# A change to a kernel

A Trainium2 kernel in raw Bass for eight cores. Each change is traced through the code before it is run; then its result is given, and at the end why.

## The inputs

From the reference program:

~~~python
kernel_name = 'mk_seq_postln_d1_jaxref_2048_e02376'
def setup_inputs(seed: int = 0):
    np.random.seed(seed)
    _w = jnp.asarray
    def _L0_attn_setup():
        import jax, jax.numpy as jnp
        import numpy as np
        D_MODEL = 2048
        NUM_HEADS = 16
        HEAD_DIM = D_MODEL // NUM_HEADS
        LAYER_IDX = 0
        NUM_LAYERS = 13
        REINIT_LAMBDA = 0.8
        def _heads(t, B, S):
            return t.reshape(B, S, NUM_HEADS, HEAD_DIM).transpose(0, 2, 1, 3)
        key = jax.random.key(seed)
        ks = jax.random.split(key, 8)
        B, S = (2, 2048)
        x = jax.random.normal(ks[0], (B, S, D_MODEL), dtype=jnp.float32)
        init = 1.0 / np.sqrt(D_MODEL)
        def w(k):
            return jax.random.uniform(k, (D_MODEL, D_MODEL), dtype=jnp.float32, minval=-init, maxval=init)
        lam_init = REINIT_LAMBDA * ((LAYER_IDX + 1) / NUM_LAYERS)
        return {'x': x, 'q1_w': w(ks[1]), 'k1_w': w(ks[2]), 'q2_w': w(ks[3]), 'k2_w': w(ks[4]), 'v_w': w(ks[5]), 'o_w': w(ks[6]), 'lambda_param': jnp.full((NUM_HEADS,), lam_init, dtype=jnp.float32)}
    _L0_attn_in = _L0_attn_setup()
    def _L0_ffn_setup():
        import jax, jax.numpy as jnp
        import numpy as np
        EPS = 1e-07
        def per_token_quant_int8(x, eps=EPS):
            absmax = jnp.max(jnp.abs(x), axis=-1, keepdims=True)
            scale = jnp.maximum(absmax, eps) / 127.0
            q = jnp.clip(jnp.round(x / scale), -128, 127).astype(jnp.int8)
            return (q, scale)
        key = jax.random.key(seed)
        k1, k2, k3, k4 = jax.random.split(key, 4)
        B, S, IN, OUT = (4, 4096, 2048, 2048)
        x = jax.random.normal(k1, (B, S, IN), dtype=jnp.float32)
        weight = jax.random.randint(k2, (OUT, IN), -127, 128, dtype=jnp.int32).astype(jnp.int8)
        w_scale = jax.random.uniform(k3, (OUT, 1), dtype=jnp.float32) * 0.01 + 0.0001
        bias = jax.random.normal(k4, (OUT,), dtype=jnp.float32)
        return {'x': x, 'weight': weight, 'w_scale': w_scale, 'bias': bias}
    _L0_ffn_in = _L0_ffn_setup()
    _d = {
        "L0_attn_x": _L0_attn_in["x"],
        "L0_attn_q1_w": _L0_attn_in["q1_w"],
        "L0_attn_k1_w": _L0_attn_in["k1_w"],
        "L0_attn_q2_w": _L0_attn_in["q2_w"],
        "L0_attn_k2_w": _L0_attn_in["k2_w"],
        "L0_attn_v_w": _L0_attn_in["v_w"],
        "L0_attn_o_w": _L0_attn_in["o_w"],
        "L0_attn_lambda_param": _L0_attn_in["lambda_param"],
        "L0_ffn_weight": _L0_ffn_in["weight"],
        "L0_ffn_w_scale": _L0_ffn_in["w_scale"],
        "L0_ffn_bias": _L0_ffn_in["bias"],
    }
    _x0 = _d["L0_attn_x"]
    _d["L0_attn_x"] = jax.random.normal(jax.random.fold_in(jax.random.key(seed), 1), (8, 2048, 2048), dtype=_x0.dtype)
    del _x0
    return _d
~~~

## The kernel

This version passes the check below. Parts that the changes do not touch are left out, as marked.

~~~python
from contextlib import ExitStack
import numpy as np
import concourse.bass as bass
import concourse.mybir as mybir
from concourse.bass_utils import run_bass_kernel_spmd
F32 = mybir.dt.float32
BF16 = mybir.dt.bfloat16
F16 = mybir.dt.float16
I8 = mybir.dt.int8
AX = mybir.AxisListType.X
OP = mybir.AluOpType
AF = mybir.ActivationFunctionType
D = 2048
S = 2048
H = 16
NC_ = 16
NT = 16
NB = 4
NM = 5
GPH = NB * NM
NSTEP = H * NT
WSLOTS = 7
PVLAG = 8
NPC = 4
PCH = NC_ // NPC
NPRE = 3
HC = H - 1
FILL = (0, 8, 8, 8, 3, 12, 12, 12, 3, 8, 12, 12, 3, 12, 12, 12)
TB_MAJOR = (0, H - 1)
INV_SQRT_HD = 1.0 / np.sqrt(128.0)
MAGIC = 12582912.0
LN_EPS = 1e-5
Q_EPS = 1e-7
INV_D = 1.0 / 2048.0
INV127 = 1.0 / 127.0
def group_of(h, grp):
    if h in TB_MAJOR:
        return grp // NM, grp % NM
    return grp % NB, grp // NB
def group_at(h, tb, m):
    return GPH * h + (tb * NM + m if h in TB_MAJOR else m * NB + tb)
def fill_units():
    units, g = [], 0
    for i in range(NPRE):
        for qr in range(4):
            units.append([(i, qr, g, c) for c in range(HC if i == 0 else H)])
            g += 1
    head = units[0][:12] + units[1][:12] + units[0][12:] + units[1][12:]
    return head + [u for grp in units[2:] for u in grp]
FUNITS = fill_units()
NFG = 4 * NPRE
FREST = sum(FILL)
FMID = (FREST + len(FUNITS)) // 2
def first_moment(i):
    if i <= NPRE:
        return i + 1
    return 6 if i == NPRE + 1 else 2 * i - 1
def first_col(i):
    return 4 if 1 <= i < NPRE else 0
def last_moment(i):
    if i < 2:
        return 5 + 2 * i
    return min(2 * i + 4, i + NT + 1)
def fill_span(qt):
    return sum(FILL[:qt]), sum(FILL[:qt + 1])
def fill_groups(lo, hi):
    return [u[2] for u in FUNITS[lo:hi] if u[3] == (HC if u[0] == 0 else H) - 1]
def build_program():
    nc = bass.Bass("TRN2", target_bir_lowering=False)
    xt_d = nc.dram_tensor("xT", [NB, 128, NC_ * 512], F32, kind="ExternalInput").ap()
    x_d = nc.dram_tensor("x", [NT, 4, 128, 512], F32, kind="ExternalInput").ap()
    w_d = nc.dram_tensor("wqkv", [H * NM, NPC, 128, PCH * 128], F32, kind="ExternalInput").ap()
    wo_d = nc.dram_tensor("wo", [NC_, 4, 128, 512], F32, kind="ExternalInput").ap()
    wf_d = nc.dram_tensor("wffn", [NC_, 4, 128, 512], I8, kind="ExternalInput").ap()
    wob_d = nc.dram_tensor("wob", [NC_, 4, 128, 512], BF16).ap()
    wsb_d = nc.dram_tensor("wsb", [128, D], F32, kind="ExternalInput").ap()
    bb_d = nc.dram_tensor("bb", [128, D], F32, kind="ExternalInput").ap()
    lam_d = nc.dram_tensor("lam", [128, H], F32, kind="ExternalInput").ap()
    out_d = nc.dram_tensor("out", [S, D], F32, kind="ExternalOutput").ap()
    osc_d = nc.dram_tensor("osc", [NT, HC, 128, 128], BF16).ap()
    with ExitStack() as top:
        E = top.enter_context
        def sems(*names):
            return [E(nc.semaphore(n)) for n in names]
# ... lines 85 to 87 left out
        sPJ, sEV, sS, sEXP, sST, sD, sPV, sOE, sVT = sems(
            "sPJ", "sEV", "sS", "sEXP", "sST", "sD", "sPV", "sOE", "sVT")
# ... lines 90 to 95 left out
        sOC = [sOC0, sOC1]
        sPU, sPX, sOF0, sOF1 = sems("sPU", "sPX", "sOF0", "sOF1")
        sOF = [sOF0, sOF1]
        sXI = sems("sXI0", "sXI1", "sXI2", "sXI3")
        sXJ = sems("sXJ0", "sXJ1", "sXJ2", "sXJ3")
        sOS = sems("sOS0", "sOS1", "sOS2", "sOS3")
        sTQ = sems("sTQ0", "sTQ1")
        sA, sF, sZ, sSQ, sQ, sZ2, sVC, sNF, sNL, sRN, sGC, sFE = sems(
            "sA", "sF", "sZ", "sSQ", "sQ", "sZ2", "sVC", "sNF", "sNL", "sRN", "sGC", "sFE")
        scale_all = E(nc.sbuf_tensor("scale_all", [128, NT], F32))
        o15 = E(nc.sbuf_tensor("o15", [128, S], BF16))
        xw = E(nc.sbuf_tensor("xw", [128, NC_ * S], BF16))
        psS = [E(nc.psum_tensor("psS0", [128, 1024], F32)), E(nc.psum_tensor("psS1", [128, 1024], F32))]
        psP = E(nc.psum_tensor("psP", [128, 1024], F32))
        psO = E(nc.psum_tensor("psO", [128, 1024], F32))
        blk = E(nc.Block())
        with ExitStack() as pc:
            C = pc.enter_context
            xr = [C(nc.sbuf_tensor(f"xr{i}", [128, D], F32)) for i in range(2)]
            oc = C(nc.sbuf_tensor("oc", [128, 2 * HC * 128], BF16))
            xr.append(C(nc.sbuf_tensor("xr2", [128, D], F32)))
            wf = C(nc.sbuf_tensor("wf", [128, NC_ * D], BF16))
            xr.append(C(nc.sbuf_tensor("xr3", [128, D], F32)))
            wsb = C(nc.sbuf_tensor("wsb_sb", [128, D], F32))
            bb = C(nc.sbuf_tensor("bb_sb", [128, D], F32))
            qb = C(nc.sbuf_tensor("qb", [128, D], BF16))
            tf = C(nc.sbuf_tensor("tf", [128, 1024], F32))
            qt_ = [C(nc.sbuf_tensor("qT0", [128, NC_, 128], BF16))]
            f16 = C(nc.sbuf_tensor("f16", [128, 1024], F16))
            qt_.append(C(nc.sbuf_tensor("qT1", [128, NC_, 128], BF16)))
            dump = C(nc.sbuf_tensor("dump", [128, 1024], BF16))
            st = C(nc.sbuf_tensor("st", [128, 16], F32))
            stp = C(nc.sbuf_tensor("stp", [128, 4 * NPRE], F32))
            mv = C(nc.sbuf_tensor("mv", [128, 4], F32))
            lv = C(nc.sbuf_tensor("lv", [128, 16], F32))
        with ExitStack() as pa:
            A = pa.enter_context
            wr = A(nc.sbuf_tensor("wr", [128, WSLOTS * 2048], BF16))
            qk = [A(nc.sbuf_tensor("qk0", [128, 4 * S], BF16))]
            vt = A(nc.sbuf_tensor("vt", [128, 2 * S], BF16))
            vv = [A(nc.sbuf_tensor("vv0", [128, NT, 128], BF16))]
            p1 = A(nc.sbuf_tensor("p1", [128, 4 * S], BF16))
            p2 = A(nc.sbuf_tensor("p2", [128, 3 * S], BF16))
            dt = [A(nc.sbuf_tensor("dt0", [128, NT, 512], BF16)), A(nc.sbuf_tensor("dt1", [128, NT, 512], BF16))]
            qk.append(A(nc.sbuf_tensor("qk1", [128, 4 * S], BF16)))
            vv.append(A(nc.sbuf_tensor("vv1", [128, NT, 128], BF16)))
            ot = A(nc.sbuf_tensor("ot", [128, 1024], BF16))
            lam_sb = A(nc.sbuf_tensor("lam_sb", [128, H], F32))
            neglam = A(nc.sbuf_tensor("neglam", [128, H], F32))
            acc = A(nc.sbuf_tensor("acc", [128, 16], F32))
            ss = A(nc.sbuf_tensor("ss", [128, 4], F32))
            rr = A(nc.sbuf_tensor("rr", [128, 4], F32))
            gg = A(nc.sbuf_tensor("gg", [128, 2], F32))
            def add_fill(ve, g):
                i, qr = g // 4, g % 4
                ve.wait_ge(sPU, g + 1)
                if qr == 0:
                    ve.wait_ge(sXI[i], 16)
                z = xr[i][:, qr * 512:(qr + 1) * 512]
                ve.scalar_tensor_tensor(z, psP[:, (g % 2) * 512:(g % 2) * 512 + 512], 1.0, z, OP.mult, OP.add,
                                        accum_out=stp[:, g:g + 1]).then_inc(sPX, 1)
            banks = [psP[:, 0:512], psP[:, 512:1024], psO[:, 0:512], psO[:, 512:1024],
                     psS[0][:, 0:512], psS[0][:, 512:1024], psS[1][:, 0:512], psS[1][:, 512:1024]]
            def vturned(h):
                return 16 * (NB + h)
            def wcount(i):
                return 16 * (i // WSLOTS + (0 if i % WSLOTS < NM else 1))
            def dest(h, tb, m):
                if m == 0:
                    return vt[:, (h % 2) * S + tb * 512:(h % 2) * S + (tb + 1) * 512]
                return qk[h % 2][:, (m - 1) * S + tb * 512:(m - 1) * S + (tb + 1) * 512]
            @blk.gpsimd
            def _(g):
                def wload(i):
                    g.dma_start(
                        out=wr[:, (i % WSLOTS) * 2048:(i % WSLOTS + 1) * 2048].rearrange("p (q t) -> p q t", q=NPC),
                        in_=w_d[i].rearrange("q p t -> p q t")).then_inc(sW[i % WSLOTS], 16)
                def xpiece(tb, p):
                    w = PCH * 512
                    g.dma_start(out=xw[:, tb * 8192 + p * w:tb * 8192 + (p + 1) * w],
                                in_=xt_d[tb][:, p * w:(p + 1) * w]).then_inc(sX[tb][p], 16)
                def wpiece(i, p):
                    w = PCH * 128
                    g.dma_start(out=wr[:, i * 2048 + p * w:i * 2048 + (p + 1) * w],
                                in_=w_d[i, p]).then_inc(sX[0][p], 16)
                for n in range(NB * NPC):
                    tb, p = n // NPC, n % NPC
                    if tb >= 1:
                        ob, op = (n - 3) // NPC, (n - 3) % NPC
                        g.wait_ge(sX[ob][op], 16 * (NM + 1) if ob == 0 else 16)
                    xpiece(tb, p)
                    if tb == 0:
                        for i in range(NM):
                            wpiece(i, p)
                wload(5)
                wload(6)
                for i in range(WSLOTS, H * NM):
                    old = i - WSLOTS
                    freed = group_at(old // NM, NB - 1, old % NM) + 1
                    g.wait_ge(sPJ, max(freed, GPH + 2 * old) if old < 2 * WSLOTS else freed)
                    if wcount(i) > 16:
                        g.wait_ge(sW[i % WSLOTS], wcount(i) - 16)
                    wload(i)
                    if i % 4 == 0 and i >= 16:
                        g.dma_start(out=wob_d[i // 4 - 4], in_=wo_d[i // 4 - 4]).then_inc(sWC, 16)
            @blk.sync
            def _(sy):
                sy.dma_start(out=lam_sb[:], in_=lam_d).then_inc(sLAM, 16)
                def vtrans(h, tb, n):
                    sy.wait_ge(sEV, group_at(h, tb + n - 1, 0) + 1)
                    if tb == 0:
                        if h >= 2:
                            sy.wait_ge(sPV, NB * (h - 1))
                        if h >= 1:
                            sy.wait_ge(sVT, vturned(h - 1))
                    sy.dma_start_transpose(out=vv[h % 2][:, 4 * tb:4 * (tb + n), :],
                                           in_=vt[:, (h % 2) * S + tb * 512:(h % 2) * S + (tb + n) * 512]
                                           ).then_inc(sVT, 16)
                def dtrans(s):
                    b, j = s // 4, s % 4
                    sy.wait_ge(sD, s + 1)
                    if b >= 1:
                        sy.wait_ge(sDT[j], 16 * b)
                    if b >= 2:
                        sy.wait_ge(sPV, b - 1)
                    sy.dma_start_transpose(
                        out=dt[b % 2][:, :, j * 128:(j + 1) * 128],
                        in_=p1[:, j * S:(j + 1) * S]).then_inc(sDT[j], 16)
                def owrite(b):
                    h, qb = b // 4, b % 4
                    sy.wait_ge(sOE, b + 1)
                    if b >= 2:
                        sy.wait_ge(sOW[b % 2], 16 * (b // 2))
                    sy.dma_start(
                        out=osc_d[qb * 4:qb * 4 + 4, h].rearrange("j p t -> p j t"),
                        in_=ot[:, (b % 2) * 512:(b % 2) * 512 + 512].rearrange("p (j t) -> p j t", j=4),
                    ).then_inc(sOW[b % 2], 16)
                def vstep(h):
                    return max((group_at(h, NB - 1, 0) - GPH * h + 1) * NC_ // 20, PVLAG - 3)
                for tb in range(NB):
                    vtrans(0, tb, 1)
                for s in range(NSTEP):
                    dtrans(s)
                    if s // NT + 1 < H and s % NT == vstep(s // NT + 1):
                        vtrans(s // NT + 1, 0, NB)
                    if s % 4 == 3 and s >= PVLAG + 1 and (s - PVLAG - 1) // 4 < NB * HC:
                        owrite((s - PVLAG - 1) // 4)
            @blk.tensor
            def _(te):
                def proj_first(tb, p, m):
                    g = tb * NM + m
                    if m == 0:
                        if tb == 0 and p == 0:
                            te.wait_ge(sX[0][1], 16 * (NM + 1))
                        te.wait_ge(sX[tb][p], 16 * (NM + 1) if tb == 0 else 16)
                    if p == 0 and g >= 8:
                        te.wait_ge(sEV, g - 7)
# ... lines 253 to 256 left out
                    if p == NPC - 1:
                        mm.then_inc(sPJ, 1)
                def proj(h, u):
                    grp, c = u // NC_, u % NC_
# ... lines 261 to 273 left out
                def score(s, j):
# ... lines 275 to 282 left out
                    for n in range(2):
                        k0 = (2 * a + 1) * S + half * 1024 + n * 512
                        mm = te.matmul(psS[k % 2][:, n * 512:(n + 1) * 512], q,
                                       qk[h % 2][:, k0:k0 + 512], start=True, stop=True)
                    mm.then_inc(sS, 1)
                def pv(b, kt):
                    h = b // 4
                    if kt == 0:
                        for j in range(4):
                            te.wait_ge(sDT[j], 16 * (b + 1))
                        te.wait_ge(sVT, vturned(h))
                        if b >= 2:
                            te.wait_ge(sOE, b - 1)
# ... lines 296 to 298 left out
                    if kt == NT - 1:
                        mm.then_inc(sPV, 1)
                for tb in range(NB):
                    for p in range(NPC):
                        for m in range(NM):
                            proj_first(tb, p, m)
                def fill(n):
                    i, qr, g, c = FUNITS[n]
                    if c == 0:
                        if g % 4 == 0:
                            te.wait_ge(sOF[i % 2], 16 * (i // 2 + 1))
                        te.wait_ge(sEV, GPH * H)
                        if g >= 2:
                            te.wait_ge(sPX, g - 1)
                    if g == 0 and c % 4 == 0:
                        te.wait_ge(sWO[c // 4], 64)
                    if c == HC:
                        te.wait_ge(sOE, NB * HC + 1)
                        lhs = o15[:, i * 128:(i + 1) * 128]
                    else:
                        lhs = oc[:, (i % 2) * HC * 128 + c * 128:(i % 2) * HC * 128 + (c + 1) * 128]
                    last = c == (HC if i == 0 else H) - 1
                    mm = te.matmul(psP[:, (g % 2) * 512:(g % 2) * 512 + 512], lhs,
                                   xw[:, c * D + qr * 512:c * D + (qr + 1) * 512], start=(c == 0), stop=last)
# ... lines 323 to 342 left out
                for half in range(2):
                    te.wait_ge(sEXP, 4 * NSTEP - 1 + half)
                    te.wait_ge(sOE, NB * HC + 1)
                    for n in range(2):
                        mm = te.matmul(psS[half][:, n * 512:(n + 1) * 512], o15[:, 0:128],
                                       xw[:, HC * D + half * 1024 + n * 512:HC * D + half * 1024 + (n + 1) * 512],
                                       start=True, stop=True)
                    mm.then_inc(sA, 1)
                for u in range(FMID, len(FUNITS)):
                    fill(u)
# ... lines 353 to 355 left out
            def _(sc):
                def oevac(b):
                    sc.wait_ge(sPV, b + 1)
                    if 2 <= b < NB * HC:
                        sc.wait_ge(sOW[b % 2], 16 * (b // 2))
                    sc.copy(ot[:, (b % 2) * 512:(b % 2) * 512 + 512] if b < NB * HC
                            else o15[:, (b % NB) * 512:(b % NB) * 512 + 512],
                            psO[:, (b % 2) * 512:(b % 2) * 512 + 512]).then_inc(sOE, 1)
                for s in range(NSTEP):
                    for j in range(4):
                        k = 4 * s + j
                        a, half = j // 2, j % 2
                        if j == 0 and s >= 4:
                            sc.wait_ge(sDT[s % 4], 16 * (s // 4))
                        if j == 2 and s >= 3:
                            sc.wait_ge(sD, s - 2)
                        sc.wait_ge(sS, k + 1)
                        base = (s % 4) * S if a == 0 else (s % 3) * S
                        out = (p1 if a == 0 else p2)[:, base + half * 1024:base + half * 1024 + 1024]
                        sc.activation(out, psS[k % 2][:], AF.Exp, scale=INV_SQRT_HD,
                                      accum_out=acc[:, (s % 4) * 4 + j:(s % 4) * 4 + j + 1]).then_inc(sEXP, 1)
                        if j == 1 and s >= PVLAG + 1 and (s - PVLAG - 1) % 4 == 0:
                            oevac((s - PVLAG - 1) // 4)
            @blk.vector
            def _(ve):
                def evac(g):
# ... lines 382 to 384 left out
                    if tb == 0 and m == 0 and h >= 2:
                        ve.wait_ge(sVT, vturned(h - 2))
                    src = banks[g % 8] if h == 0 else psP[:, (g % 2) * 512:(g % 2) * 512 + 512]
                    ve.tensor_copy(dest(h, tb, m), src).then_inc(sEV, 1)
                def combine(s):
                    h, r = s // NT, s % 2
                    a4 = (s % 4) * 4
                    pa_, pb_ = p1[:, (s % 4) * S:(s % 4 + 1) * S], p2[:, (s % 3) * S:(s % 3 + 1) * S]
                    ve.wait_ge(sEXP, 4 * s + 4)
                    ve.tensor_tensor(ss[:, 2 * r:2 * r + 2], acc[:, a4:a4 + 4:2], acc[:, a4 + 1:a4 + 4:2],
                                     OP.add).then_inc(sST, 1)
                    ve.wait_ge(sST, 4 * s + 1)
                    ve.reciprocal(rr[:, 2 * r:2 * r + 2], ss[:, 2 * r:2 * r + 2]).then_inc(sST, 1)
                    ve.wait_ge(sST, 4 * s + 2)
                    ve.tensor_scalar(gg[:, r:r + 1], rr[:, 2 * r + 1:2 * r + 2], neglam[:, h:h + 1], None,
                                     OP.mult).then_inc(sST, 1)
                    ve.tensor_scalar(pa_, pa_, rr[:, 2 * r:2 * r + 1], None, OP.mult).then_inc(sST, 1)
                    ve.wait_ge(sST, 4 * s + 4)
                    ve.scalar_tensor_tensor(pa_, pb_, gg[:, r:r + 1], pa_, OP.mult, OP.add).then_inc(sD, 1)
                ve.wait_ge(sLAM, 16)
                ve.tensor_scalar(neglam[:], lam_sb[:], -1.0, None, OP.mult)
# ... lines 406 to 417 left out
                combine(NSTEP - 1)
                for g in fill_groups(FREST, FMID):
                    add_fill(ve, g)
        psA = psS
        psF = [[psP, psO], psS]
        @blk.gpsimd
        def _(g):
            def woload(c):
                g.wait_ge(sPJ, group_at(H - 1, c // 4, NM - 1) + 1)
                g.dma_start(out=xw[:, c * D:(c + 1) * D].rearrange("p (q t) -> p q t", q=4),
                            in_=wob_d[c].rearrange("q p t -> p q t")).then_inc(sWO[c // 4], 16)
            def ocfirst(i):
                b = NB * (HC - 1) + i // 4
                g.wait_ge(sOW[b % 2], 16 * (b // 2 + 1))
                if i >= 2:
                    g.wait_ge(sPU, 4 * (i - 1))
                    g.wait_ge(sOF[i % 2], 16 * (i // 2))
                g.dma_start(
                    out=oc[:, (i % 2) * HC * 128:(i % 2 + 1) * HC * 128].rearrange("p (h t) -> p h t", h=HC),
                    in_=osc_d[i].rearrange("h p t -> p h t")).then_inc(sOF[i % 2], 16)
            def xload(i):
                g.dma_start(out=xr[i % 4][:].rearrange("p (q t) -> p q t", q=4),
                            in_=x_d[i].rearrange("q p t -> p q t")).then_inc(sXI[i % 4], 16)
            def wfload(c):
                g.dma_start(out=wf[:, c * D:(c + 1) * D].rearrange("p (q t) -> p q t", q=4),
                            in_=wf_d[c].rearrange("q p t -> p q t")).then_inc(sWF[c // 4], 16)
            def at_step(qt):
                g.wait_ge(sS, 4 * (NT * HC + qt))
            g.wait_ge(sWC, 16 * NC_)
            for c in range(8):
                woload(c)
            ocfirst(0)
            for c in range(8, NC_):
                woload(c)
            xload(0)
            at_step(4)
            ocfirst(1)
            xload(1)
            ocfirst(2)
            at_step(8)
            xload(2)
            g.wait_ge(sVT, 16 * (NB + H - 1))
            g.wait_ge(sPV, NB * HC)
            for c in range(6):
                at_step(9 + c)
                wfload(c)
            ocfirst(3)
            g.wait_ge(sPV, NB * H - 1)
            for c in range(14, 16):
                wfload(c)
            g.wait_ge(sD, NSTEP)
            for c in range(11, 14):
                wfload(c)
            gn = [0]
            def tick(inst):
                gn[0] += 1
                inst.then_inc(sGC, 1)
                g.wait_ge(sGC, gn[0])
            def moments(n, scol, col):
                g.wait_ge(sSQ, 2 * n)
                m, e = mv[:, 0:1], mv[:, 1:2]
                var, r0, t = (lv[:, col + j:col + j + 1] for j in range(3))
                r, nb = lv[:, col + 4:col + 5], lv[:, col + 5:col + 6]
                tick(g.tensor_tensor(mv[:, 2:4], st[:, scol:scol + 2], st[:, scol + 2:scol + 4], OP.add))
                tick(g.tensor_scalar(mv[:, 0:2], mv[:, 2:4], INV_D, None, OP.mult))
                tick(g.tensor_tensor(t, m, m, OP.mult))
                tick(g.tensor_tensor(t, e, t, OP.subtract))
                tick(g.tensor_scalar(var, t, LN_EPS, None, OP.add))
                tick(g.tensor_tensor(r0, var, lv[:, 15:16], OP.pow))
                tick(g.tensor_tensor(t, r0, r0, OP.mult))
                tick(g.tensor_tensor(t, t, var, OP.mult))
                tick(g.tensor_scalar(t, t, -0.5, 1.5, OP.mult, OP.add))
                tick(g.tensor_tensor(r, r0, t, OP.mult))
                tick(g.tensor_tensor(t, m, r, OP.mult))
                g.tensor_scalar(nb, t, -1.0, None, OP.mult).then_inc(sRN, 1)
            def first(i):
                if 1 <= i < NPRE:
                    g.wait_ge(sPX, 4 * i + 4)
                    tick(g.tensor_tensor(st[:, 4:8:2], stp[:, 4 * i:4 * i + 2], stp[:, 4 * i + 2:4 * i + 4], OP.add))
                moments(first_moment(i), first_col(i), 0)
            tick(g.memset(lv[:, 15:16], -0.5))
            first(0)
            for j in range(4):
# ... lines 501 to 503 left out
            first(1)
            first(2)
            first(3)
            for i in range(NT):
                moments(last_moment(i), 8 + 4 * (i % 2), 8)
                if i == 0:
                    first(4)
                if 2 <= i < NT - 3:
                    first(i + 3)
        @blk.sync
        def _(sy):
            def ocload(i):
                if i == 4:
                    sy.wait_ge(sPU, NFG)
                else:
                    sy.wait_ge(sA, 2 * (i - 3))
                if i >= 6:
                    sy.wait_ge(sOC[i % 2], 16 * (i // 2 - 2))
                sy.dma_start(
                    out=oc[:, (i % 2) * HC * 128:(i % 2 + 1) * HC * 128].rearrange("p (h t) -> p h t", h=HC),
                    in_=osc_d[i].rearrange("h p t -> p h t")).then_inc(sOC[i % 2], 16)
            def qtrans(i):
                sy.wait_ge(sQ, 2 * (i + 1))
                if i >= 2:
                    sy.wait_ge(sF, 2 * (i - 1))
                    sy.wait_ge(sTQ[i % 2], 16 * (i // 2))
                sy.dma_start_transpose(out=qt_[i % 2][:], in_=qb[:]).then_inc(sTQ[i % 2], 16)
            def xload(i):
                sy.wait_ge(sOS[i % 4], 32 * (i // 4))
                sy.dma_start(out=xr[i % 4][:].rearrange("p (q t) -> p q t", q=4),
                             in_=x_d[i].rearrange("q p t -> p q t")).then_inc(sXJ[i % 4], 16)
            def store(i):
                for half in range(2):
                    sy.wait_ge(sNL, 2 * i + half + 1)
                    sy.dma_start(out=out_d[i * 128:(i + 1) * 128, half * 1024:(half + 1) * 1024],
                                 in_=xr[i % 4][:, half * 1024:(half + 1) * 1024]).then_inc(sOS[i % 4], 16)
            sy.wait_ge(sOW[0], 16 * NB * HC // 2)
            sy.wait_ge(sOW[1], 16 * NB * HC // 2)
            ocload(4)
            sy.wait_ge(sPV, NB * H)
            sy.dma_start(out=xr[3][:].rearrange("p (q t) -> p q t", q=4),
                         in_=x_d[3].rearrange("q p t -> p q t")).then_inc(sXJ[3], 16)
# ... lines 546 to 560 left out
        def _(te):
            def outproj(i):
                if i == NPRE:
                    te.wait_ge(sOF[i % 2], 16 * (i // 2 + 1))
                else:
                    te.wait_ge(sOC[i % 2], 16 * (i // 2 - 1))
                te.wait_ge(sOE, NB * HC + 1 + i // 4)
                for half in range(2):
                    te.wait_ge(sZ, 2 * (i - NPRE) + half + 1)
                    for c in range(NC_):
                        lhs = (o15[:, i * 128:(i + 1) * 128] if c == HC else
                               oc[:, (i % 2) * HC * 128 + c * 128:(i % 2) * HC * 128 + (c + 1) * 128])
                        for n in range(2):
                            mm = te.matmul(
                                psA[half][:, n * 512:(n + 1) * 512], lhs,
                                xw[:, c * D + half * 1024 + n * 512:c * D + half * 1024 + (n + 1) * 512],
                                start=(c == 0), stop=(c == NC_ - 1))
                    mm.then_inc(sA, 1)
            def ffn(i):
                te.wait_ge(sTQ[i % 2], 16 * (i // 2 + 1))
                for half in range(2):
                    if i == 0:
                        te.wait_ge(sPX, NFG)
                        te.wait_ge(sOE, NB * H)
                    elif i == NT - 2:
                        te.wait_ge(sZ, 2 * (NT - NPRE + 1))
                    elif i == NT - 1:
                        te.wait_ge(sFE, 2 * (i - 2) + half + 1)
                    else:
                        te.wait_ge(sFE, 2 * (i - 1) + half + 1)
                    for c in range(NC_):
                        if i == 0 and half == 0 and c % 4 == 0:
                            te.wait_ge(sWF[c // 4], 64)
                        for n in range(2):
                            mm = te.matmul(
                                psF[i == NT - 2][half][:, n * 512:(n + 1) * 512],
                                qt_[i % 2][:, c, :],
                                wf[:, c * D + half * 1024 + n * 512:c * D + half * 1024 + (n + 1) * 512],
                                start=(c == 0), stop=(c == NC_ - 1))
                    mm.then_inc(sF, 1)
            outproj(NPRE)
            for i in range(NT):
                ffn(i)
                if i == 0:
                    outproj(NPRE + 1)
                if i >= 2 and i + NPRE < NT:
                    outproj(i + NPRE)
        @blk.scalar
        def _(sc):
            nsq = [0]
            def squares(i, half, col):
                nsq[0] += 1
                if nsq[0] >= 2:
                    sc.wait_ge(sSQ, nsq[0] - 1)
                sc.activation(dump[:], xr[i % 4][:, half * 1024:(half + 1) * 1024], AF.Square,
                              accum_out=st[:, col + 2 * half + 1:col + 2 * half + 2]).then_inc(sSQ, 1)
            def normalise(i, n, col, sem):
                sc.wait_ge(sRN, n)
                for half in range(2):
                    y = xr[i % 4][:, half * 1024:(half + 1) * 1024]
                    sc.activation(y, y, AF.Identity, scale=lv[:, col + 4:col + 5],
                                  bias=lv[:, col + 5:col + 6]).then_inc(sem, 1)
            def first_norm(i):
                for half in range(2):
                    if 1 <= i < NPRE:
                        sc.wait_ge(sPX, 4 * i + 2 * half + 2)
                    else:
                        sc.wait_ge(sZ, 2 * (i if i == 0 else i - NPRE + 1) + half + 1)
                    squares(i, half, first_col(i))
                normalise(i, first_moment(i), 0, sNF)
            def last_norm(i):
                for half in range(2):
                    sc.wait_ge(sZ2, 2 * i + half + 1)
                    squares(i, half, 8 + 4 * (i % 2))
                normalise(i, last_moment(i), 8, sNL)
            first_norm(0)
            for b in range(NB * H - 2, NB * H):
                sc.wait_ge(sPV, b + 1)
                sc.copy(o15[:, (b % NB) * 512:(b % NB + 1) * 512],
                        psO[:, (b % 2) * 512:(b % 2 + 1) * 512]).then_inc(sOE, 1)
            first_norm(1)
            first_norm(2)
            first_norm(3)
            for i in range(NT):
                last_norm(i)
                if i == 0:
                    first_norm(4)
                if 2 <= i < NT - 3:
                    first_norm(i + 3)
        @blk.vector
        def _(ve):
            vn = [0]
            def tick(inst):
                vn[0] += 1
                inst.then_inc(sVC, 1)
            def fence():
                ve.wait_ge(sVC, vn[0])
            def add_x(i, half):
                k = 2 * (i if i == 0 else i - NPRE + 1) + half
                ve.wait_ge(sA, k + 1)
                if half == 0:
                    if i == 0:
                        ve.wait_ge(sPX, 4)
                    elif i == NPRE:
                        ve.wait_ge(sXJ[i], 16)
                    else:
                        ve.wait_ge(sXJ[i % 4], 16 * (i // 4 + (1 if i % 4 == NPRE else 0)))
                z = xr[i % 4][:, half * 1024:(half + 1) * 1024]
                ve.scalar_tensor_tensor(z, psA[half][:], 1.0, z, OP.mult, OP.add,
                                        accum_out=st[:, 2 * half:2 * half + 1]).then_inc(sZ, 1)
            def quantise(i):
                y = xr[i % 4][:]
                am, inv = lv[:, 6:7], lv[:, 7:8]
                ve.wait_ge(sNF, 2 * i + 2)
                tick(ve.tensor_reduce(am, y, AX, OP.max, apply_absolute_value=True))
                fence()
                tick(ve.tensor_scalar(scale_all[:, i:i + 1], am, Q_EPS, INV127, OP.max, OP.mult))
                fence()
                tick(ve.reciprocal(inv, scale_all[:, i:i + 1]))
                fence()
                if i >= 1:
                    ve.wait_ge(sTQ[(i - 1) % 2], 16 * ((i - 1) // 2 + 1))
                for half in range(2):
                    hs = slice(half * 1024, (half + 1) * 1024)
                    tick(ve.tensor_scalar(tf[:], xr[i % 4][:, hs], inv, MAGIC, OP.mult, OP.add))
                    fence()
                    ve.tensor_scalar(qb[:, hs], tf[:], MAGIC, None, OP.subtract).then_inc(sQ, 1)
                    ve.wait_ge(sQ, 2 * i + half + 1)
            def add_ffn(i, half):
                hs = slice(half * 1024, (half + 1) * 1024)
                z = xr[i % 4][:, hs]
                c = 8 + 4 * (i % 2) + 2 * half
                if i >= 2:
                    ve.wait_ge(sNL, 2 * (i - 1))
                ve.wait_ge(sF, 2 * i + half + 1)
                ve.scalar_tensor_tensor(tf[:], psF[i == NT - 2][half][:], scale_all[:, i:i + 1], wsb[:, hs],
                                        OP.mult, OP.mult).then_inc(sFE, 1)
                ve.wait_ge(sFE, 2 * i + half + 1)
                tick(ve.tensor_tensor(f16[:], tf[:], bb[:, hs], OP.add))
                fence()
                ve.scalar_tensor_tensor(z, f16[:], 1.0, z, OP.mult, OP.add,
                                        accum_out=st[:, c:c + 1]).then_inc(sZ2, 1)
                ve.wait_ge(sZ2, 2 * i + half + 1)
            add_x(0, 0)
            add_x(0, 1)
# ... lines 706 to 713 left out
            for i in range(NT):
                if i == NT - 3:
                    quantise(NT - 1)
                add_ffn(i, 0)
                add_ffn(i, 1)
                if i < 2:
                    quantise(i + 3)
                if 3 <= i < NT - 3:
                    quantise(i + 2)
# ... lines 723 to 725 left out
                if 2 <= i < NT - 3:
                    add_x(i + 3, 0)
                    add_x(i + 3, 1)
    return nc
_NC_CACHE = None
def kernel(L0_attn_x, L0_attn_q1_w, L0_attn_k1_w, L0_attn_q2_w, L0_attn_k2_w,
           L0_attn_v_w, L0_attn_o_w, L0_attn_lambda_param,
           L0_ffn_weight, L0_ffn_w_scale, L0_ffn_bias):
    global _NC_CACHE
    B = L0_attn_x.shape[0]
    def head_major(w):
        wt = np.ascontiguousarray(np.asarray(w).T)
        return wt.reshape(16, 128, 16, 128).transpose(2, 1, 0, 3)
    parts = [head_major(w) for w in (L0_attn_v_w, L0_attn_q1_w, L0_attn_k1_w,
                                     L0_attn_q2_w, L0_attn_k2_w)]
    wqkv = np.stack(parts, axis=1).reshape(16 * 5, 128, 4, 4 * 128)
    wqkv = np.ascontiguousarray(wqkv.transpose(0, 2, 1, 3))
    def quarters(a):
        return np.ascontiguousarray(a.reshape(16, 128, 4, 512).transpose(0, 2, 1, 3))
    wo = quarters(np.asarray(L0_attn_o_w).T)
    wffn = quarters(np.asarray(L0_ffn_weight).T)
    wsb = np.ascontiguousarray(np.broadcast_to(
        np.asarray(L0_ffn_w_scale)[:, 0][None, :], (128, 2048)))
    bb = np.ascontiguousarray(np.broadcast_to(
        np.asarray(L0_ffn_bias)[None, :], (128, 2048)))
    lam = np.ascontiguousarray(np.broadcast_to(
        np.asarray(L0_attn_lambda_param)[None, :], (128, 16)))
    if _NC_CACHE is None:
        _NC_CACHE = build_program()
    nc = _NC_CACHE
    in_maps = []
    for b in range(B):
        xb = np.ascontiguousarray(np.asarray(L0_attn_x[b]))
        xt = xb.T.reshape(16, 128, 4, 512).transpose(2, 1, 0, 3)
        in_maps.append({
            "xT": np.ascontiguousarray(xt).reshape(4, 128, 16 * 512),
            "x": quarters(xb),
            "wqkv": wqkv, "wo": wo, "wffn": wffn,
            "wsb": wsb, "bb": bb, "lam": lam,
        })
    res = run_bass_kernel_spmd(nc, in_maps, core_ids=list(range(8)))
    out = np.stack([np.asarray(r["out"]) for r in res.results], axis=0)
    return out.astype(np.float32)
~~~

## The check

Each version is built for the chip and then run in the instruction-level simulator with its race detector on. The run must end, and the outputs must be finite and agree with the reference within bounds. A version can fail by a data race, a semaphore race, a deadlock, NaN or inf, wrong values, a read of memory that it has not written, or a refusal by the build. The simulator fills memory that was never written with NaN and refuses most reads of bytes that still belong to an earlier tile. The race detector takes semaphore waits and drains, with what follows from them, as order. Queue order serves between TensorE's matmuls and transposes, except in the row-tile case below; on another engine it does not order a compute instruction's write after an earlier compute instruction's read, whatever the distance. It also counts as data races, when nothing orders them, two engines on one PSUM bank and 32-partition quadrant, reads included; two matmuls from different row tiles of one tiling mode into one bank and quadrant; and two Pool instructions in which different Q7 cores both read or both write the same 16 partitions, the cores being counted from each operand's start partition. A wait on an engine's compute instruction covers its earlier compute instructions. Most reads of SBUF or PSUM bytes last written under another tensor's name are refused, padding included.

## Change 1, to the kernel above

~~~diff
--- before.py
+++ after.py
@@ -25,7 +25,7 @@
 PCH = NC_ // NPC
 NPRE = 3
 HC = H - 1
-FILL = (0, 8, 8, 8, 3, 12, 12, 12, 3, 8, 12, 12, 3, 12, 12, 12)
+FILL = (3, 12, 9, 0, 3, 12, 12, 12, 3, 12, 12, 12, 3, 12, 12, 12)
 TB_MAJOR = (0, H - 1)
 INV_SQRT_HD = 1.0 / np.sqrt(128.0)
 MAGIC = 12582912.0
@@ -45,8 +45,9 @@
         for qr in range(4):
             units.append([(i, qr, g, c) for c in range(HC if i == 0 else H)])
             g += 1
-    head = units[0][:12] + units[1][:12] + units[0][12:] + units[1][12:]
-    return head + [u for grp in units[2:] for u in grp]
+    for a, b, n in ((0, 1, 12), (4, 5, HC)):
+        units[a], units[b] = units[a][:n] + units[b][:n], units[a][n:] + units[b][n:]
+    return [u for grp in units for u in grp]
 FUNITS = fill_units()
 NFG = 4 * NPRE
 FREST = sum(FILL)
@@ -77,7 +78,7 @@
     bb_d = nc.dram_tensor("bb", [128, D], F32, kind="ExternalInput").ap()
     lam_d = nc.dram_tensor("lam", [128, H], F32, kind="ExternalInput").ap()
     out_d = nc.dram_tensor("out", [S, D], F32, kind="ExternalOutput").ap()
-    osc_d = nc.dram_tensor("osc", [NT, HC, 128, 128], BF16).ap()
+    osc_d = nc.dram_tensor("osc", [NT, 128, HC * 128], BF16).ap()
     with ExitStack() as top:
         E = top.enter_context
         def sems(*names):
@@ -100,8 +101,8 @@
         sXJ = sems("sXJ0", "sXJ1", "sXJ2", "sXJ3")
         sOS = sems("sOS0", "sOS1", "sOS2", "sOS3")
         sTQ = sems("sTQ0", "sTQ1")
-        sA, sF, sZ, sSQ, sQ, sZ2, sVC, sNF, sNL, sRN, sGC, sFE = sems(
-            "sA", "sF", "sZ", "sSQ", "sQ", "sZ2", "sVC", "sNF", "sNL", "sRN", "sGC", "sFE")
+        sA, sF, sZ, sSQ, sQ, sZ2, sVC, sNF, sNL, sNE, sVAR, sSD, sRN, sGC, sFE = sems(
+            "sA", "sF", "sZ", "sSQ", "sQ", "sZ2", "sVC", "sNF", "sNL", "sNE", "sVAR", "sSD", "sRN", "sGC", "sFE")
         scale_all = E(nc.sbuf_tensor("scale_all", [128, NT], F32))
         o15 = E(nc.sbuf_tensor("o15", [128, S], BF16))
         xw = E(nc.sbuf_tensor("xw", [128, NC_ * S], BF16))
@@ -111,10 +112,17 @@
         blk = E(nc.Block())
         with ExitStack() as pc:
             C = pc.enter_context
-            xr = [C(nc.sbuf_tensor(f"xr{i}", [128, D], F32)) for i in range(2)]
-            oc = C(nc.sbuf_tensor("oc", [128, 2 * HC * 128], BF16))
-            xr.append(C(nc.sbuf_tensor("xr2", [128, D], F32)))
-            wf = C(nc.sbuf_tensor("wf", [128, NC_ * D], BF16))
+            xr1 = C(nc.sbuf_tensor("xr1", [128, D], F32))
+            oc1 = C(nc.sbuf_tensor("oc1", [128, HC * 128], BF16))
+            st = C(nc.sbuf_tensor("st", [128, 16], F32))
+            stp = C(nc.sbuf_tensor("stp", [128, 4 * NPRE], F32))
+            mv = C(nc.sbuf_tensor("mv", [128, 4], F32))
+            lv = C(nc.sbuf_tensor("lv", [128, 32], F32))
+            xr0 = C(nc.sbuf_tensor("xr0", [128, D], F32))
+            xr = [xr0, xr1, C(nc.sbuf_tensor("xr2", [128, D], F32))]
+            wfa = C(nc.sbuf_tensor("wfa", [128, 4 * D], BF16))
+            oc = [C(nc.sbuf_tensor("oc0", [128, HC * 128], BF16)), oc1]
+            wfb = C(nc.sbuf_tensor("wfb", [128, (NC_ - 4) * D], BF16))
             xr.append(C(nc.sbuf_tensor("xr3", [128, D], F32)))
             wsb = C(nc.sbuf_tensor("wsb_sb", [128, D], F32))
             bb = C(nc.sbuf_tensor("bb_sb", [128, D], F32))
@@ -124,10 +132,6 @@
             f16 = C(nc.sbuf_tensor("f16", [128, 1024], F16))
             qt_.append(C(nc.sbuf_tensor("qT1", [128, NC_, 128], BF16)))
             dump = C(nc.sbuf_tensor("dump", [128, 1024], BF16))
-            st = C(nc.sbuf_tensor("st", [128, 16], F32))
-            stp = C(nc.sbuf_tensor("stp", [128, 4 * NPRE], F32))
-            mv = C(nc.sbuf_tensor("mv", [128, 4], F32))
-            lv = C(nc.sbuf_tensor("lv", [128, 16], F32))
         with ExitStack() as pa:
             A = pa.enter_context
             wr = A(nc.sbuf_tensor("wr", [128, WSLOTS * 2048], BF16))
@@ -160,6 +164,8 @@
                 return 16 * (NB + h)
             def wcount(i):
                 return 16 * (i // WSLOTS + (0 if i % WSLOTS < NM else 1))
+            def wf_at(c, lo, hi):
+                return wfa[:, c * D + lo:c * D + hi] if c < 4 else wfb[:, (c - 4) * D + lo:(c - 4) * D + hi]
             def dest(h, tb, m):
                 if m == 0:
                     return vt[:, (h % 2) * S + tb * 512:(h % 2) * S + (tb + 1) * 512]
@@ -227,7 +233,7 @@
                     if b >= 2:
                         sy.wait_ge(sOW[b % 2], 16 * (b // 2))
                     sy.dma_start(
-                        out=osc_d[qb * 4:qb * 4 + 4, h].rearrange("j p t -> p j t"),
+                        out=osc_d[qb * 4:qb * 4 + 4, :, h * 128:(h + 1) * 128].rearrange("j p t -> p j t"),
                         in_=ot[:, (b % 2) * 512:(b % 2) * 512 + 512].rearrange("p (j t) -> p j t", j=4),
                     ).then_inc(sOW[b % 2], 16)
                 def vstep(h):
@@ -316,7 +322,7 @@
                         te.wait_ge(sOE, NB * HC + 1)
                         lhs = o15[:, i * 128:(i + 1) * 128]
                     else:
-                        lhs = oc[:, (i % 2) * HC * 128 + c * 128:(i % 2) * HC * 128 + (c + 1) * 128]
+                        lhs = oc[i % 2][:, c * 128:(c + 1) * 128]
                     last = c == (HC if i == 0 else H) - 1
                     mm = te.matmul(psP[:, (g % 2) * 512:(g % 2) * 512 + 512], lhs,
                                    xw[:, c * D + qr * 512:c * D + (qr + 1) * 512], start=(c == 0), stop=last)
@@ -418,6 +424,28 @@
                 combine(NSTEP - 1)
                 for g in fill_groups(FREST, FMID):
                     add_fill(ve, g)
+        def moments(e, tick, n, scol, col, late=0):
+            e.wait_ge(sSQ, 2 * n)
+            m, x2 = mv[:, 0:1], mv[:, 1:2]
+            var, r0, t = (lv[:, col + j:col + j + 1] for j in range(3))
+            r, nb = lv[:, col + 4:col + 5], lv[:, col + 5:col + 6]
+            tick(e.tensor_tensor(mv[:, 2:4], st[:, scol:scol + 2], st[:, scol + 2:scol + 4], OP.add))
+            tick(e.tensor_scalar(mv[:, 0:2], mv[:, 2:4], INV_D, None, OP.mult))
+            tick(e.tensor_tensor(t, m, m, OP.mult))
+            tick(e.tensor_tensor(t, x2, t, OP.subtract))
+            if late:
+                e.tensor_scalar(var, t, LN_EPS, None, OP.add).then_inc(sVAR, 1)
+                e.wait_ge(sSD, late)
+                tick(e.reciprocal(r0, lv[:, col + 3:col + 4]))
+            else:
+                tick(e.tensor_scalar(var, t, LN_EPS, None, OP.add))
+                tick(e.tensor_tensor(r0, var, lv[:, 15:16], OP.pow))
+            tick(e.tensor_tensor(t, r0, r0, OP.mult))
+            tick(e.tensor_tensor(t, t, var, OP.mult))
+            tick(e.tensor_scalar(t, t, -0.5, 1.5, OP.mult, OP.add))
+            tick(e.tensor_tensor(r, r0, t, OP.mult))
+            tick(e.tensor_tensor(t, m, r, OP.mult))
+            e.tensor_scalar(nb, t, -1.0, None, OP.mult).then_inc(sRN, 1)
         psA = psS
         psF = [[psP, psO], psS]
         @blk.gpsimd
@@ -432,36 +460,49 @@
                 if i >= 2:
                     g.wait_ge(sPU, 4 * (i - 1))
                     g.wait_ge(sOF[i % 2], 16 * (i // 2))
-                g.dma_start(
-                    out=oc[:, (i % 2) * HC * 128:(i % 2 + 1) * HC * 128].rearrange("p (h t) -> p h t", h=HC),
-                    in_=osc_d[i].rearrange("h p t -> p h t")).then_inc(sOF[i % 2], 16)
+                g.dma_start(out=oc[i % 2][:], in_=osc_d[i]).then_inc(sOF[i % 2], 16)
             def xload(i):
                 g.dma_start(out=xr[i % 4][:].rearrange("p (q t) -> p q t", q=4),
                             in_=x_d[i].rearrange("q p t -> p q t")).then_inc(sXI[i % 4], 16)
             def wfload(c):
-                g.dma_start(out=wf[:, c * D:(c + 1) * D].rearrange("p (q t) -> p q t", q=4),
+                g.dma_start(out=wf_at(c, 0, D).rearrange("p (q t) -> p q t", q=4),
                             in_=wf_d[c].rearrange("q p t -> p q t")).then_inc(sWF[c // 4], 16)
-            def at_step(qt):
-                g.wait_ge(sS, 4 * (NT * HC + qt))
+            def at_step(h, qt):
+                g.wait_ge(sS, 4 * (NT * h + qt))
+            g.wait_ge(sPJ, GPH * HC)
+            at_step(HC - 1, 1)
+            xload(0)
             g.wait_ge(sWC, 16 * NC_)
             for c in range(8):
+                at_step(HC - 1, 4 + c)
                 woload(c)
+            g.wait_ge(sVT, vturned(HC - 1))
             ocfirst(0)
-            for c in range(8, NC_):
+            for c in range(8, 12):
+                at_step(HC - 1, 12 + (c - 8) // 2)
                 woload(c)
-            xload(0)
-            at_step(4)
+            for c in range(12, 15):
+                woload(c)
+            at_step(HC, 3)
+            woload(15)
             ocfirst(1)
+            at_step(HC, 5)
             xload(1)
+            at_step(HC, 8)
             ocfirst(2)
-            at_step(8)
+            at_step(HC, 9)
             xload(2)
-            g.wait_ge(sVT, 16 * (NB + H - 1))
-            g.wait_ge(sPV, NB * HC)
-            for c in range(6):
-                at_step(9 + c)
+            for c in range(2):
+                at_step(HC, 11 + 2 * c)
                 wfload(c)
             ocfirst(3)
+            at_step(HC, 14)
+            wfload(2)
+            at_step(HC, 15)
+            g.wait_ge(sVT, vturned(HC))
+            g.wait_ge(sPV, NB * HC)
+            for c in range(3, 6):
+                wfload(c)
             g.wait_ge(sPV, NB * H - 1)
             for c in range(14, 16):
                 wfload(c)
@@ -473,28 +514,11 @@
                 gn[0] += 1
                 inst.then_inc(sGC, 1)
                 g.wait_ge(sGC, gn[0])
-            def moments(n, scol, col):
-                g.wait_ge(sSQ, 2 * n)
-                m, e = mv[:, 0:1], mv[:, 1:2]
-                var, r0, t = (lv[:, col + j:col + j + 1] for j in range(3))
-                r, nb = lv[:, col + 4:col + 5], lv[:, col + 5:col + 6]
-                tick(g.tensor_tensor(mv[:, 2:4], st[:, scol:scol + 2], st[:, scol + 2:scol + 4], OP.add))
-                tick(g.tensor_scalar(mv[:, 0:2], mv[:, 2:4], INV_D, None, OP.mult))
-                tick(g.tensor_tensor(t, m, m, OP.mult))
-                tick(g.tensor_tensor(t, e, t, OP.subtract))
-                tick(g.tensor_scalar(var, t, LN_EPS, None, OP.add))
-                tick(g.tensor_tensor(r0, var, lv[:, 15:16], OP.pow))
-                tick(g.tensor_tensor(t, r0, r0, OP.mult))
-                tick(g.tensor_tensor(t, t, var, OP.mult))
-                tick(g.tensor_scalar(t, t, -0.5, 1.5, OP.mult, OP.add))
-                tick(g.tensor_tensor(r, r0, t, OP.mult))
-                tick(g.tensor_tensor(t, m, r, OP.mult))
-                g.tensor_scalar(nb, t, -1.0, None, OP.mult).then_inc(sRN, 1)
             def first(i):
                 if 1 <= i < NPRE:
                     g.wait_ge(sPX, 4 * i + 4)
                     tick(g.tensor_tensor(st[:, 4:8:2], stp[:, 4 * i:4 * i + 2], stp[:, 4 * i + 2:4 * i + 4], OP.add))
-                moments(first_moment(i), first_col(i), 0)
+                moments(g, tick, first_moment(i), first_col(i), 0)
             tick(g.memset(lv[:, 15:16], -0.5))
             first(0)
             for j in range(4):
@@ -504,11 +528,11 @@
             first(1)
             first(2)
             first(3)
-            for i in range(NT):
-                moments(last_moment(i), 8 + 4 * (i % 2), 8)
+            for i in range(NT - 3):
+                moments(g, tick, last_moment(i), 8 + 4 * (i % 2), 8)
                 if i == 0:
                     first(4)
-                if 2 <= i < NT - 3:
+                if i >= 2:
                     first(i + 3)
         @blk.sync
         def _(sy):
@@ -519,9 +543,7 @@
                     sy.wait_ge(sA, 2 * (i - 3))
                 if i >= 6:
                     sy.wait_ge(sOC[i % 2], 16 * (i // 2 - 2))
-                sy.dma_start(
-                    out=oc[:, (i % 2) * HC * 128:(i % 2 + 1) * HC * 128].rearrange("p (h t) -> p h t", h=HC),
-                    in_=osc_d[i].rearrange("h p t -> p h t")).then_inc(sOC[i % 2], 16)
+                sy.dma_start(out=oc[i % 2][:], in_=osc_d[i]).then_inc(sOC[i % 2], 16)
             def qtrans(i):
                 sy.wait_ge(sQ, 2 * (i + 1))
                 if i >= 2:
@@ -534,7 +556,10 @@
                              in_=x_d[i].rearrange("q p t -> p q t")).then_inc(sXJ[i % 4], 16)
             def store(i):
                 for half in range(2):
-                    sy.wait_ge(sNL, 2 * i + half + 1)
+                    if i == NT - 1 and half == 1:
+                        sy.wait_ge(sNE, 1)
+                    else:
+                        sy.wait_ge(sNL, 2 * i + half + 1)
                     sy.dma_start(out=out_d[i * 128:(i + 1) * 128, half * 1024:(half + 1) * 1024],
                                  in_=xr[i % 4][:, half * 1024:(half + 1) * 1024]).then_inc(sOS[i % 4], 16)
             sy.wait_ge(sOW[0], 16 * NB * HC // 2)
@@ -569,7 +594,7 @@
                     te.wait_ge(sZ, 2 * (i - NPRE) + half + 1)
                     for c in range(NC_):
                         lhs = (o15[:, i * 128:(i + 1) * 128] if c == HC else
-                               oc[:, (i % 2) * HC * 128 + c * 128:(i % 2) * HC * 128 + (c + 1) * 128])
+                               oc[i % 2][:, c * 128:(c + 1) * 128])
                         for n in range(2):
                             mm = te.matmul(
                                 psA[half][:, n * 512:(n + 1) * 512], lhs,
@@ -595,7 +620,7 @@
                             mm = te.matmul(
                                 psF[i == NT - 2][half][:, n * 512:(n + 1) * 512],
                                 qt_[i % 2][:, c, :],
-                                wf[:, c * D + half * 1024 + n * 512:c * D + half * 1024 + (n + 1) * 512],
+                                wf_at(c, half * 1024 + n * 512, half * 1024 + (n + 1) * 512),
                                 start=(c == 0), stop=(c == NC_ - 1))
                     mm.then_inc(sF, 1)
             outproj(NPRE)
@@ -615,8 +640,11 @@
                 sc.activation(dump[:], xr[i % 4][:, half * 1024:(half + 1) * 1024], AF.Square,
                               accum_out=st[:, col + 2 * half + 1:col + 2 * half + 2]).then_inc(sSQ, 1)
             def normalise(i, n, col, sem):
+                if sem is sNL and i >= NT - 3:
+                    sc.wait_ge(sVAR, i + 4 - NT)
+                    sc.activation(lv[:, col + 3:col + 4], lv[:, col:col + 1], AF.Sqrt).then_inc(sSD, 1)
                 sc.wait_ge(sRN, n)
-                for half in range(2):
+                for half in range(1 if n == 2 * NT else 2):
                     y = xr[i % 4][:, half * 1024:(half + 1) * 1024]
                     sc.activation(y, y, AF.Identity, scale=lv[:, col + 4:col + 5],
                                   bias=lv[:, col + 5:col + 6]).then_inc(sem, 1)
@@ -655,6 +683,9 @@
                 inst.then_inc(sVC, 1)
             def fence():
                 ve.wait_ge(sVC, vn[0])
+            def settle(inst):
+                tick(inst)
+                fence()
             def add_x(i, half):
                 k = 2 * (i if i == 0 else i - NPRE + 1) + half
                 ve.wait_ge(sA, k + 1)
@@ -716,6 +747,8 @@
                     quantise(NT - 1)
                 add_ffn(i, 0)
                 add_ffn(i, 1)
+                if i >= NT - 3:
+                    moments(ve, settle, last_moment(i), 8 + 4 * (i % 2), 8, i + 4 - NT)
                 if i < 2:
                     quantise(i + 3)
                 if 3 <= i < NT - 3:
@@ -726,6 +759,9 @@
                 if 2 <= i < NT - 3:
                     add_x(i + 3, 0)
                     add_x(i + 3, 1)
+            ve.wait_ge(sRN, 2 * NT)
+            y = xr[(NT - 1) % 4][:, 1024:2048]
+            ve.tensor_scalar(y, y, lv[:, 12:13], lv[:, 13:14], OP.mult, OP.add).then_inc(sNE, 1)
     return nc
 _NC_CACHE = None
 def kernel(L0_attn_x, L0_attn_q1_w, L0_attn_k1_w, L0_attn_q2_w, L0_attn_k2_w,
~~~

### Trace

1. Hunks in order.
- `FILL`: running sums become 3, 15, 24, 24, 27, 39, 51, 63, 66, 78, 90, 102, 105, 117, 129, 141; FMID = (141+188)//2 = 164.
- `fill_units`: groups 4 and 5 defer their c=15 unit.
- `osc_d` becomes [16,128,1920]; `owrite`, `ocfirst` and `ocload` follow.
- New semaphores sNE, sVAR, sSD.
- The `pc` stack is reordered; `oc` and `wf` are split; `lv` has 32 columns; `st`, `stp`, `mv`, `lv` move forward.
- `wf_at` and `oc[i % 2]` are used in `fill`, `outproj`, `ffn`, `wfload`.
- `moments` takes an engine and gains a `late` path.
- The GpSimd load order is rewritten; its moments loop stops at tile 12.
- `store(15)` half 1 waits on sNE; ScalarE gains a Sqrt and drops the last half; VectorE does moments 13..15 and that half.

2. Layout in bytes per partition, packed, both stacks from one base.
`pa`: wr 0-28672 (slot k at 4096k), qk0 to 45056, vt to 53248 (halves meet at 49152), vv0 to 57344, p1 to 73728, p2 to 86016, dt0 to 102400, dt1 to 118784, qk1 to 135168, vv1 to 139264, ot to 141312.
New `pc`: xr1 0-8192, oc1 to 12032, st+stp+mv+lv = 64+48+16+128 to 12288, xr0 to 20480, xr2 to 28672, wfa to 45056, oc0 to 48896, wfb to 98048, xr3 to 106240, and the rest to 143104.
Top level: 64+4096+65536 = 69696. The total is 212800, against about 208 KiB = 212992 on the Trainium skill page "SBUF — State Buffer". The old total was 212736, so it fits. The allocator's padding of the small tensors is not printed; the offsets below are the packed ones.

3. Does `xload(0)` overwrite live weights? xr0 covers slots 3 and 4. Weights 73 and 74 (head 14) are their last tenants; head 15 uses 75..79, slots 5, 6, 0, 1, 2. `g.wait_ge(sPJ, GPH * HC)` = 300 covers all head-14 projections. xr0 ends exactly at 20480, where weight 75 begins, so no byte is shared.

4. oc1 (slot 2), xr1 (slots 0, 1), xr2 (slots 5, 6) lie over head 15's weights. `woload(12)` waits `sPJ >= group_at(15, 3, 4) + 1` = 320, the last projection, and `ocfirst(1)`, `xload(1)`, `xload(2)` are issued after it on the same queue. The small tensors lie in slot 2 too. `stp` is first written after sPU >= 1 and `st` after sA or sZ, all from matmuls later than the projections; the `lv` memset follows the 320 wait. Every column that `moments` reads has a writer under its own name, `lv[:, 11]` being the Sqrt.

5. `ocfirst(0)` writes 45056-48896, inside vt's even half, last read by `vtrans(14)`. `g.wait_ge(sVT, vturned(HC - 1))` = 288 is that completion, and `vtrans(15)` waits for 288 before it issues, so the count is unambiguous. The source needs `owrite` b = 0, 4, .., 56, all on sOW[0]; the wait is 464, met by `owrite(56)` at s = 235. The slice `[.., h*128:(h+1)*128]` fills all 1920 columns over heads 0..14. `ocfirst(2)` waits sPU >= 4 and `ocfirst(3)` sPU >= 8, the ends of the readers of those buffers.

6. Weight loads over attention buffers.
- c = 0..3: wfa equals qk0, last read by the scores of step 239; `at_step(HC, 11)` is sS >= 1004 > 960.
- c = 4, 5: 48896-57088 spans vt and vv0; `sVT >= vturned(15)` and `sPV >= 60` precede them.
- c = 14, 15: 89856-98048 in dt0, last block 62, behind `sPV >= 63`.
- c = 11..13: 77568-89856 in p2 and dt0, behind `sD >= 256` and the previous wait.
- c = 6..10: the lines are left out. Their ranges move by 256 bytes (c=6 ends at 61184 < 61440, c=7 at 65280 < 65536, c=9 at 73472 < 73728), crossing no new p1 slot edge.
- xr3 (98048-106240) is loaded behind `sPV >= 64`. bb ends at 122624, qT0 at 134912 < 135168, qT1 at 141056: each overlaps the same tensors as before.

7. Can the new pacing form a cycle? Units: g0/g1 0-29, g2 30-44, g3 45-59, g4 60-74, g5 75-89, the two c=15 units 90 and 91, g6 from 92, g7 108-123, g8 from 124.
- Unit 0 (step 0) needs sOF[0], sEV 320, sWO[0], all from head-14 work.
- Unit 8 needs sWO[2], issued behind `at_step(14, 13)`.
- Unit 24 (step 4) needs `woload(15)`, behind `at_step(HC, 3)` = sS 972, reached at the end of step 2.
- Unit 60 (step 7) needs `ocfirst(1)`, issued right after that.
- Unit 75 needs sPX >= 4; g3 ended in step 7.
- Unit 90 (step 11) needs sOE 61, from `oevac(60)` at s = 249, step 9.
- `ocfirst(3)` blocks until unit 123 (step 14); of the `oc` loads, unit 124 needs only `ocfirst(2)`, which is earlier.
- Unit 92 needs sPX >= 5, `add_fill(4)`, whose group ends in the same step 11, and which needs `xload(1)` from step 5. Where VectorE places that call is left out. The printed `combine(NSTEP - 1)` stands after the loop.
g4 and g5 accumulate in different banks (g % 2), and sPU still rises in group order. No printed wait closes a cycle.

8. Hand-over of `moments`. GpSimd ends with n = 28 (last 12) and 29 (first 15); `last_moment` gives 30, 31, 32 for tiles 13..15. VectorE waits `sSQ >= 60`. Those squares follow ScalarE's `sRN >= 29` wait, so GpSimd's use of `mv`, `lv` and its sRN increments are all earlier. The wait also covers ScalarE's earlier `normalise` in `last_norm(12)`, which read `lv[:, 12:14]`.

9. The late path, rounds 1..3. `var` is written with sVAR+1; the Sqrt waits `sVAR >= i + 4 - NT`; VectorE waits `sSD >= late`, then reads `lv[:, 11]`. The next Sqrt overwrites that column only after the next sVAR, which comes from a later VectorE instruction. `settle` fences each dependent pair, and the unfenced `nb` write is covered by the next tick before `t` is rewritten. `st` columns from `add_ffn` are behind its own sZ2 wait. ScalarE never waits here on anything VectorE issues after the round it is in. 1/sqrt(var) with the Newton step gives the same quantity as `pow`.

10. Last tile. `n == 2 * NT` holds only for tile 15, so sNL ends at 31; `store(15)` half 0 waits 31, `add_ffn(15)` waits 28. VectorE waits `sRN >= 32` and rewrites `xr[3][:, 1024:2048]`, whose Square read is covered by sSQ 64. ScalarE writes only the other half. Both pointer scalars are fp32, as the page "VectorE: DVE Perf Modes" requires a shared dtype.

11. Weighing. No printed line yields a fault. The riskiest new access is `xload(0)` into xr0 while head 15's weights are live in the adjacent slot; it is closed by `g.wait_ge(sPJ, GPH * HC)` and the exact 12288 offset. Any padding among the small tensors would turn it into a data race. Second is the same-step dependence of unit 92 on unprinted VectorE placement. The version is expected to pass.

Verdict before the run: it passes the check (chance of passing: 68 in 100).

### Result

The version failed with a data race.

~~~text
RaceCondition: Single-core race (core 0)
READ(wr) without proper synchronization with prior op WRITE(xr0) that updates sXI0 to 16, but this READ only waited on sXI0 >= 0. The prior op is SDMA packets on SWDGE queue 0 (qPoolDynamic) engines 0,1,2,3,4,5,6,7,8,9,10,11,12,13,14,15 (#127 on engine 0).
Prior Instruction I-17611 :  PL DMACopy out=[dt.float32@xr0_set:[[2048, 128], [512, 4], [1, 512]]] in=[dt.float32@x_set:[[512, 128], [65536, 4], [1, 512]]] queue=qPoolDynamic mode=Copy oob_is_err=True cce_op=AluOpType.bypass single_packet=False ant_dge_precooked=False  update:S[sXI0]+=16
Current Instruction I-10863 :  PE Matmult out=[dt.float32@psP_set+512:[[1024, 128], [1, 512]]] in=[dt.bfloat16@xw_set+8192:[[32768, 128], [1, 512]], dt.bfloat16@wr_set+10240:[[14336, 128], [1, 128]]] start_tensor_calc=True stop_tensor_calc=False tile_size=(128, 128) tile_position=(0, 0) 
~~~

## Trying a fix

Step 11 names this fault: padding among the small tensors makes `xload(0)` race. The read `wr+10240` is element 5 * 2048, byte 20480, slot 5, which holds weight 75 for group 305. `stp` (48 bytes) and `mv` (16) likely round up to 32-byte units, pushing `xr0` past 20480.

~~~diff
--- before.py
+++ after.py
@@ -116,7 +116,7 @@
             oc1 = C(nc.sbuf_tensor("oc1", [128, HC * 128], BF16))
             st = C(nc.sbuf_tensor("st", [128, 16], F32))
-            stp = C(nc.sbuf_tensor("stp", [128, 4 * NPRE], F32))
-            mv = C(nc.sbuf_tensor("mv", [128, 4], F32))
-            lv = C(nc.sbuf_tensor("lv", [128, 32], F32))
+            stp = C(nc.sbuf_tensor("stp", [128, 16], F32))
+            mv = C(nc.sbuf_tensor("mv", [128, 16], F32))
+            lv = C(nc.sbuf_tensor("lv", [128, 16], F32))
             xr0 = C(nc.sbuf_tensor("xr0", [128, D], F32))
             xr = [xr0, xr1, C(nc.sbuf_tensor("xr2", [128, D], F32))]
~~~

Four tensors of 64 bytes fill 12032 to 12288 whether the allocator pads to 32 or to 64 bytes, so `xr0` covers slots 3 and 4 exactly and touches neither weight 79 below nor weight 75 above. Printed code uses `lv` only up to column 15. The packed total stays 212800. A coarser padding would defeat this, and faults in head 15 may have been hidden, with the placement of `add_fill` unprinted. Chance of passing: 80 in 100.

The patched version passed the check.

The run confirms that sizing the small tensors to 64 bytes each removes the race; the patched version was not run on a chip. It does not tell rounding to 32 bytes from rounding to 64. "weight 75 for group 305" is an inference, since the body of `proj` is left out. The patch cures the fault by placement, adds no wait, and gives up only `lv`'s 16 added columns, which no printed line uses.

## Why change 1 failed

Moving `xload(0)` ahead of head 15's projections, behind a wait for head 14's only, is safe only while `xr0` shares no byte with head 15's slots. In the original kernel the load followed `woload(15)` and its wait for sPJ 320, the last projection.

The message itself reports that `xr0` shares bytes with `wr` from element 10240, which the packed offsets exclude. The deciding rule is that the allocator rounds each tensor's bytes per partition up to a multiple of some unit. The size of that unit is inferred from the two runs. Rounding to 16 bytes would have left the failing version at 256 bytes with no overlap. Rounding to 32 gives it 288, and `xr0` spans 12320-20512; rounding to 64 gives 320. The patched sizes come to 256 under either, so both fit the runs. No wait is needed once no byte is shared.

A chip would be harmed: with rounding to 32, 32 bytes of x per partition replace 16 bf16 elements of weight 75, which the code still reads in later head-15 groups.

The trace in hindsight. Step 2 summed "st+stp+mv+lv = 64+48+16+128 to 12288" as packed and admitted that the padding was unknown. Step 3 still closed on "xr0 ends exactly at 20480" and "so no byte is shared". Both are false for the failing version, and they rested a margin of zero on an unchecked assumption. The printed shapes showed the exposure: `stp` and `mv`, whose sizes are not multiples of 32, had newly moved ahead of `xr0`, and no wait backed the boundary. Step 11 named this access and its condition, yet forecast a pass.

With rounding to 32 bytes, every offset from `xr0` on is 32 higher in the failing version: `pc` ends at 143136, the total is 212832, and step 6's shift is 288. Step 6's "wfa equals qk0" is then false as well: `wfa` spans 28704-45088, and its last 32 bytes lie in `vt`. Only `wfload(3)` writes them, behind the wait for `vturned(HC)`, so no second race follows from that. The second concern, unit 92, stands unchanged in the patched version, which ran to its end in the simulator.

To carry over. When a change aliases a buffer flush against a live one with no wait between them, sum the offsets with each preceding small tensor rounded up (to 32 bytes at the least), and treat the boundary as open if the packed and rounded sums differ.
